# A change to a kernel

A Trainium2 kernel in raw Bass. Each change is traced through the code before it is run; then its result is given, and at the end why.

## The inputs

From the reference program:

~~~python
kernel_name = 'mk_macaron_d1_jaxref_r8_dd4d49'
~~~

The reference program's inputs, by name, type and shape:

~~~text
L0_attn_X: float32 [16, 256, 128]
L0_attn_Wq: float32 [2048, 128]
L0_attn_Wk: float32 [2048, 128]
L0_attn_Wv: float32 [2048, 128]
L0_attn_Wo: float32 [128, 2048]
L0_attn_lambda_q1: float32 [8, 128]
L0_attn_lambda_k1: float32 [8, 128]
L0_attn_lambda_q2: float32 [8, 128]
L0_attn_lambda_k2: float32 [8, 128]
L0_attn_rms_scale: float32 [256]
L0_ffn_gamma: float32 [128]
L0_ffn_wq: float32 [1024, 128]
L0_ffn_keys: float32 [8, 32, 2, 64]
L0_ffn_table_down: float32 [8192, 128]
L0_ffn_table_up: float32 [8192, 128]
~~~

## The kernel

This version passes the check below. Parts that the changes do not touch are left out, as marked.

~~~python
import math
from contextlib import ExitStack
import concourse.bass as bass
from concourse import mybir
F32 = mybir.dt.float32
BF16 = mybir.dt.bfloat16
ALU = mybir.AluOpType
ACT = mybir.ActivationFunctionType
AX = mybir.AxisListType
P = 128
HEADS = 8
DIM_HEAD = 128
KEYS = 32
EXPERTS = KEYS * KEYS
TOPK = 16
EPS = 1e-5
NORM_FLOOR = 1e-12
LAMBDA_INIT = 0.8 - 0.6 * math.exp(-0.3 * 1)
LOWEST = -3.0e38
BLOCKS = [(0, 1, 16), (1, 1, 8), (2, 2, 5), (4, 4, 3), (8, 8, 1)]
# ... lines 21 to 27 stand in the diff
    def __add__(self, k):
        return Count(self.j, self.a, self.b + k)
    def __sub__(self, k):
        return self + (-k)
    def __mul__(self, k):
        return Count(self.j, self.a * k, self.b * k)
    def odd(self):
        assert self.a % 2 == 0
        return self.b % 2
    def value(self):
        if isinstance(self.j, int):
            return self.a * self.j + self.b
        return self.j * self.a + self.b if self.a else self.b
def reach(engine, sem, count):
    v = count.value() if isinstance(count, Count) else count
    if not isinstance(v, int) or v > 0:
        engine.wait_ge(sem, v)
def build(nc, x, wq16, keysT, gamma, wq_a, wk_a, wv_a, wvT, woT, rms, lam_q, lam_k, downT, up,
# ... lines 46 to 51 left out
    with ctx:
        def sb(name, shape, dt=F32):
            return ctx.enter_context(nc.sbuf_tensor(name, shape, dt))
        def ps(name, shape):
            return ctx.enter_context(nc.psum_tensor(name, shape, F32))
        def sem(name):
            return ctx.enter_context(nc.semaphore(name))
# ... lines 59 to 63 left out
        down = sb("down", [P, EXPERTS])
        up_sb = sb("up_sb", [P, EXPERTS // P, P])
        select_f = sb("select_f", [P, EXPERTS])
        select_sb = sb("select_sb", [P, EXPERTS], BF16)
        ident_sb = sb("ident_sb", [P, P])
        ident_b = sb("ident_b", [P, P], BF16)
        ones = sb("ones", [P, P])
        wqa_sb = sb("wqa_sb", [P, 2 * HEADS, P])
        wka_sb = sb("wka_sb", [P, 2 * HEADS, P])
        wva_sb = sb("wva_sb", [P, 2 * HEADS, P])
        woT_sb = sb("woT_sb", [P, 2 * HEADS, P])
        rms_sb = sb("rms_sb", [P, 2])
        m_sb = sb("m_sb", [P, 2 * HEADS, P])
        wn_sb = sb("wn_sb", [P, HEADS, 3 * P])
        lamq_sb = sb("lamq_sb", [P, 2 * HEADS])
        lamk_sb = sb("lamk_sb", [P, 2 * HEADS])
        lam_prod = sb("lam_prod", [P, 2 * HEADS])
        lam_exp = sb("lam_exp", [P, 2, HEADS])
        neg_lam = sb("neg_lam", [P, HEADS])
        z = sb("z", [P, P])
        zT = sb("zT", [P, 2, P])
        sim = sb("sim", [P, 2, 2 * HEADS, KEYS])
        high_mid = sb("high_mid", [P, HEADS, 2, 2 * KEYS], BF16)
        rest_mid = sb("rest_mid", [P, HEADS, 2 * KEYS])
        low = sb("low", [P, HEADS, 2 * KEYS], BF16)
        high_midT = sb("high_midT", [P, 2, HEADS, P], BF16)
        lowT = sb("lowT", [P, 2, HEADS // 2, P], BF16)
        stats = sb("stats", [P, 6])
        meanvar = sb("meanvar", [P, 2])
        scale = sb("scale", [P, 3])
# ... lines 94 to 106 left out
        bias = sb("bias", [P, 2, HEADS])
        e_buf = sb("e_buf", [P, 2, EXPERTS])
        w_buf = sb("w_buf", [P, 2, EXPERTS])
        p_acc = sb("p_acc", [P, 2, EXPERTS])
        act_h = sb("act_h", [P, 2, EXPERTS])
        g_buf = sb("g_buf", [P, EXPERTS])
        gT = sb("gT", [P, EXPERTS])
# ... lines 114 to 116 left out
        ascale = sb("ascale", [P, 2])
        r_sb = sb("r_sb", [P, 2, P])
        xl = sb("xl", [P, 2, P])
        xlT = sb("xlT", [P, 2 * P])
        t_sb = sb("t_sb", [P, 4 * P])
        row_max = sb("row_max", [P, 4])
# ... lines 123 to 129 stand in the diff
        yT = sb("yT", [P, 2 * P])
        squares = sb("squares", [P, 2, 2 * P])
        sq_sum = sb("sq_sum", [P, 2])
        inv_a = sb("inv_a", [P, 2])
        inv_b = sb("inv_b", [P, 2])
        mean_sq = sb("mean_sq", [P, 2])
# ... lines 136 to 145 stand in the diff
        consts_in = sem("consts_in")
        att_w_in = sem("att_w_in")
        lam_in = sem("lam_in")
        ones_set = sem("ones_set")
        consts_b = sem("consts_b")
        w_sim_mm = sem("w_sim_mm")
        w_sim_ready = sem("w_sim_ready")
        lam_mul = sem("lam_mul")
        lam_mm = sem("lam_mm")
# ... lines 155 to 163 left out
        z_ready = sem("z_ready")
        zT_mm = sem("zT_mm")
        zT_ready = sem("zT_ready")
        sim_mm = sem("sim_mm")
        sim_ready = sem("sim_ready")
# ... lines 169 to 176 stand in the diff
        z_ln_ready = sem("z_ln_ready")
        bias_ready = sem("bias_ready")
        h_mm = sem("h_mm")
        gelu_done = sem("gelu_done")
        scores_ready = sem("scores_ready")
# ... lines 182 to 185 left out
        gT_mm = sem("gT_mm")
        gT_ready = sem("gT_ready")
        out_mm = sem("out_mm")
        x_updated = sem("x_updated")
# ... lines 190 to 193 left out
        xlT_ready = sem("xlT_ready")
        t_mm = sem("t_mm")
        t_ready = sem("t_ready")
        att_scores = sem("att_scores")
        neg_max_ready = sem("neg_max_ready")
        att_exp = sem("att_exp")
        a_ready = sem("a_ready")
        aT_mm = sem("aT_mm")
        aT_ready = sem("aT_ready")
# ... lines 203 to 208 stand in the diff
        att_added = sem("att_added")
        vector_step = sem("vector_step")
        stored = sem("stored")
        block = ctx.enter_context(nc.Block())
        def tile_of(n):
# ... lines 214 to 223 left out
        def steps_of(j):
            if isinstance(j, int):
                if j <= 0:
                    return [(k, Count(0, 0, 2 * (j + 1) + k)) for k in range(2)]
                if j >= BATCHES - 1:
                    return [(k, Count(0, 0, LAST - 3 + 2 * (j - BATCHES + 1) + k)) for k in range(2)]
            return [(k, Count(j, 4, k)) for k in range(STEPS)]
        RUNS = [(0, 1), (2, 3), (4, LAST - 4), (LAST - 3, LAST - 2), (LAST - 1, LAST)]
        def in_run(n, d):
            if not isinstance(n.j, int):
                return True
            first, last = next(run for run in RUNS if run[0] <= n.value() <= run[1])
            return first <= n.value() + d <= last
        def attention_stages(j, units):
            if isinstance(j, int) and not 0 <= j < BATCHES:
                return [[] for _ in range(units)]
            todo = [[] for _ in range(32)]
# ... lines 241 to 247 stand in the diff
            if units == 32:
                return todo
            return [todo[2 * u] + todo[2 * u + 1] for u in range(units)]
        def all_rounds(engine, one_round):
            for j in range(-1, LOOP[0]):
# ... lines 253 to 258 left out
        def _(sp):
# ... lines 260 to 262 left out
            sp.dma_start(ident_sb[:, :], ident).then_inc(consts_in, 16)
            sp.dma_start(x_all[:, 0:4, :], x[:, 0:4, :]).then_inc(x_in, 16)
            sp.dma_start(select_f[:, :], select).then_inc(consts_in, 16)
            sp.dma_start(down[:, :], downT).then_inc(tables_in, 16)
            sp.dma_start(up_sb[:, :, :], up).then_inc(tables_in, 16)
# ... lines 268 to 271 left out
            sp.dma_start(wva_sb[:, :, :], wv_a).then_inc(att_w_in, 16)
            sp.dma_start(woT_sb[:, :, :], woT).then_inc(att_w_in, 16)
            sp.dma_start(rms_sb[:, :], rms).then_inc(att_w_in, 16)
            sp.dma_start(wn_sb[:, :, 0:2 * P], wvT).then_inc(att_w_in, 16)
            sp.dma_start(x_all[:, 4:TILES, :], x[:, 4:TILES, :]).then_inc(x_in, 16)
            with sp.Fori(0, BATCHES - 2) as b:
                sp.wait_ge(x_updated, b * 4 + 8)
                sp.dma_start(out[:, bass.ds(b * 2, 2), :], x_all[:, bass.ds(b * 2, 2), :]).then_inc(stored, 16)
            for b in range(BATCHES - 2, BATCHES):
                sp.wait_ge(x_updated, LAST + 1 - 2 * (BATCHES - 1 - b))
                sp.dma_start(out[:, 2 * b:2 * b + 2, :], x_all[:, 2 * b:2 * b + 2, :]).then_inc(stored, 16)
            sp.wait_ge(stored, 16 * BATCHES)
# ... lines 284 to 293 stand in the diff
                    half = slice(q * 512, (q + 1) * 512)
                    mm(s_ps[:, h % 2, half], high_midT[:, n.odd(), h, :], select_sb[:, half],
                       start=True, stop=False)
                for q in range(2):
                    half = slice(q * 512, (q + 1) * 512)
                    last = mm(s_ps[:, h % 2, half], lowT[r:r + 64, n.odd(), h // 2, :],
                              select_sb[r:r + 64, half], start=False, stop=True)
# ... lines 301 to 382 stand in the diff
                last = mm(misc[:, g * KEYS:(g + 1) * KEYS], wq16_sb[:, p * HEADS + h, :], keys_sb[:, g, :],
                          start=True, stop=True)
# ... lines 385 to 391 stand in the diff
                          start=True, stop=True)
# ... lines 393 to 401 stand in the diff
            pe.wait_ge(consts_b, 2)
            pe.wait_ge(tables_in, 32)
            pe.wait_ge(w_sim_ready, 2)
            pe.wait_ge(lam_exped, 1)
            pe.wait_ge(m_ready, 1)
            def begin(n):
# ... lines 408 to 415 stand in the diff
                stages = attention_stages(j, UNITS * len(steps))
                if isinstance(j, int) and j == 0:
                    pe.wait_ge(n_ready, 1)
# ... lines 419 to 444 stand in the diff
        def _(act):
            go = nc.scalar.activation
            def head_exp(n, h):
                g = n * UNITS + h
                if h == 0:
                    reach(act, bias_ready, n + 1)
                reach(act, scores_ready, g + 1)
                go(e_buf[:, h % 2, :], s_ps[:, h % 2, :], ACT.Exp,
                   bias=bias[:, n.odd(), h:h + 1]).then_inc(exp_done, 1)
            def copy_zT(m):
                reach(act, zT_mm, m + 1)
                go(zT[:, m.odd(), :], misc[:, 0:P], ACT.Copy).then_inc(zT_ready, 1)
            def copy_sim(m):
                reach(act, sim_mm, m + 1)
# ... lines 459 to 473 stand in the diff
            def best_ln(m):
                reach(act, z_sum_ready, m + 1)
                go(z_ln[:, :], z_sum[:, :], ACT.Ln).then_inc(z_ln_ready, 1)
            def attention(stage, j, h):
# ... lines 478 to 527 stand in the diff
            def one_round(j):
                steps = steps_of(j)
                stages = attention_stages(j, UNITS * len(steps))
                for k, n in steps:
                    if not in_run(n, -1):
                        begin(n)
# ... lines 534 to 549 stand in the diff
                            copy_gT(n - 1)
                        if u == 4 and in_run(n, 2):
                            copy_zT(n + 2)
# ... lines 553 to 561 stand in the diff
        @block.gpsimd
        def _(pool):
            pool.memset(ones[:, :], 1.0).then_inc(ones_set, 1)
            pool.memset(minus_half[:, :], -0.5).then_inc(half_set, 1)
            pool.wait_ge(half_set, 1)
            def inverse_root(dst, src):
                return nc.gpsimd.tensor_tensor(dst, src, minus_half[:, 0:src.shape[1]], ALU.pow)
            def z_scale(m):
                reach(pool, var_ready, m + 1)
                inverse_root(scale[:, 2:3], scale[:, 1:2]).then_inc(scale_ready, 1)
            def parts(m):
                reach(pool, high_ready, m + 1)
                scores = sim[:, m.odd(), :, :].rearrange("p (h a) k -> p h (a k)", a=2)
                nc.gpsimd.tensor_tensor(rest_mid[:, :, :], scores, high_mid[:, :, 0, :],
                                        ALU.subtract).then_inc(parts_step, 1)
                nc.gpsimd.tensor_tensor(high_mid[:, :, 1, :], scores, high_mid[:, :, 0, :],
                                        ALU.subtract).then_inc(parts_step, 1)
                reach(pool, parts_step, m * 2 + 2)
                nc.gpsimd.tensor_tensor(low[:, :, :], rest_mid[:, :, :], high_mid[:, :, 1, :],
                                        ALU.subtract).then_inc(parts_ready, 1)
            def attention(stage, j, h):
                a = Count(j, HEADS, h or 0)
# ... lines 584 to 590 stand in the diff
                steps = steps_of(j)
                stages = attention_stages(j, UNITS * len(steps))
                for k, n in steps:
                    if not in_run(n, -1):
                        z_scale(n)
# ... lines 596 to 601 stand in the diff
                            reach(pool, head_added, added)
                            nc.gpsimd.tensor_tensor(p_acc[:, n.odd(), :], p_acc[:, n.odd(), :],
                                                    w_buf[:, added.odd(), :],
                                                    ALU.add).then_inc(head_added, 1)
                        if h == 2 and in_run(n, 2):
# ... lines 607 to 617 stand in the diff
        @block.vector
        def _(dve):
            v = nc.vector
            made = [0]
            def step(ins):
                ins.then_inc(vector_step, 1)
                made[0] += 1
                return made[0]
            def use(number):
                dve.wait_ge(vector_step, number)
# ... lines 628 to 635 left out
            def variance(m):
                use(step(v.bn_stats(out=stats[:, :], in_=x_rows(tile_of(m)))))
                use(step(v.bn_aggr(out=meanvar[:, :], in_=stats[:, :])))
                use(step(v.tensor_scalar(scale[:, 0:1], meanvar[:, 1:2], EPS, NORM_FLOOR ** 2 / P,
                                         ALU.add, ALU.mult)))
                v.tensor_tensor(scale[:, 1:2], meanvar[:, 1:2], scale[:, 0:1], ALU.max).then_inc(var_ready, 1)
            def normalize(m):
                reach(dve, scale_ready, m + 1)
                reach(dve, zT_mm, m)
                v.tensor_scalar(z[:, :], x_rows(tile_of(m)), meanvar[:, 0:1], scale[:, 2:3],
                                ALU.subtract, ALU.mult).then_inc(z_ready, 1)
            def sort_scores(m, heads):
                groups = [(h, p) for h in heads for p in range(2)]
                done = [step(v.max(top[:, h, p, 0:8], sim[:, m.odd(), 2 * h + p, :])) for h, p in groups]
                for i, (h, p) in enumerate(groups):
                    use(done[i])
                    done[i] = step(v.match_replace(out=rest[:, 2 * h + p, :], in_to_replace=top[:, h, p, 0:8],
                                                   in_values=sim[:, m.odd(), 2 * h + p, :], imm_value=LOWEST))
                for i, (h, p) in enumerate(groups):
                    use(done[i])
                    done[i] = step(v.max(top[:, h, p, 8:16], rest[:, 2 * h + p, :]))
                return done[-1]
            def candidates(sorted_at):
                use(sorted_at)
                at = 0
                for a0, rows, cols in BLOCKS:
# ... lines 662 to 665 left out
                    done = step(v.tensor_tensor(o, xs, ys, ALU.add))
                    at += rows * cols
                return done
            def sort_candidates(heads, made_at):
                use(made_at)
                done = [step(v.max(best[:, h, 0:8], cands[:, h, :])) for h in heads]
                for i, h in enumerate(heads):
                    use(done[i])
                    done[i] = step(v.match_replace(out=cands_a[:, h, :], in_to_replace=best[:, h, 0:8],
                                                   in_values=cands[:, h, :], imm_value=LOWEST))
                for i, h in enumerate(heads):
                    use(done[i])
                    done[i] = step(v.max(best[:, h, 8:16], cands_a[:, h, :]))
                for i, h in enumerate(heads):
                    use(done[i])
                    done[i] = step(v.match_replace(out=cands_b[:, h, :], in_to_replace=best[:, h, 8:16],
                                                   in_values=cands_a[:, h, :], imm_value=LOWEST))
                return done[-1]
            def threshold(m, sorted_at):
                use(sorted_at)
# ... lines 686 to 688 left out
                use(step(v.reduce_max(next_best[:, :], cands_b[:, :, :], AX.X)))
                use(step(v.tensor_tensor(next_best[:, :], next_best[:, :], best[:, :, TOPK - 1], ALU.add)))
                return step(v.tensor_scalar(thr[:, m.odd(), :], next_best[:, :], 0.5, None, ALU.mult))
            def sum_best(m):
                reach(dve, best_e_ready, m + 1)
                v.reduce_sum(z_sum[:, :], best_e[:, :, :], AX.X).then_inc(z_sum_ready, 1)
            def head_bias(m):
                reach(dve, z_ln_ready, m + 1)
                v.scalar_tensor_tensor(bias[:, m.odd(), :], z_ln[:, :], -1.0, best[:, :, 0],
                                       ALU.mult, ALU.subtract).then_inc(bias_ready, 1)
            def mask(n, h):
                g = n * UNITS + h
                reach(dve, exp_done, g + 1)
                if h == 0:
                    reach(dve, g_ready, n - 1)
                    dst = p_acc[:, n.odd(), :]
                else:
                    added = n * (UNITS - 1) + (h - 1)
                    reach(dve, head_added, added - 1)
                    dst = w_buf[:, added.odd(), :]
                v.scalar_tensor_tensor(dst, s_ps[:, h % 2, :], thr[:, n.odd(), h:h + 1],
                                       e_buf[:, h % 2, :], ALU.is_ge, ALU.mult).then_inc(mask_done, 1)
# ... lines 711 to 717 stand in the diff
                    reach(dve, x_updated, n - 1 if in_run(n, -1) else n)
                    done = [step(v.bn_stats(out=astats[:, q, :], in_=x_rows(j * 2 + q))) for q in range(2)]
                    for q in range(2):
                        use(done[q])
                        done[q] = step(v.bn_aggr(out=ameanvar[:, q, :], in_=astats[:, q, :]))
                    use(done[1])
                    v.tensor_scalar(avar[:, :], ameanvar[:, :, 1], EPS, None, ALU.add).then_inc(avar_ready, 1)
                elif stage == "normalize":
                    reach(dve, ascale_ready, Count(j, 1, 1))
                    reach(dve, yT_mm, a)
                    for q in range(2):
# ... lines 729 to 760 stand in the diff
                                                      ALU.mult, ALU.add)
                    last.then_inc(att_added, 1)
            dve.wait_ge(consts_in, 32)
            v.tensor_copy(select_sb[:, :], select_f[:, :]).then_inc(consts_b, 1)
            v.tensor_copy(ident_b[:, :], ident_sb[:, :]).then_inc(consts_b, 1)
            dve.wait_ge(lam_in, 32)
            v.tensor_tensor(lam_prod[:, :], lamq_sb[:, :], lamk_sb[:, :], ALU.mult).then_inc(lam_mul, 1)
            dve.wait_ge(w_sim_mm, 1)
            v.tensor_scalar(w_sim[:, :], misc[:, 0:512], gamma_sb[:, 0:1], None, ALU.mult).then_inc(w_sim_ready, 1)
            dve.wait_ge(tables_in, 32)
            v.tensor_scalar(down[:, :], down[:, :], gamma_sb[:, 0:1], None, ALU.mult).then_inc(w_sim_ready, 1)
            dve.wait_ge(lam_exped, 1)
            v.scalar_tensor_tensor(neg_lam[:, :], lam_exp[:, 1, :], -LAMBDA_INIT, lam_exp[:, 0, :],
                                   ALU.add, ALU.subtract)
            dve.wait_ge(att_w_in, 96)
            for e in range(2):
                wo_half = woT_sb[:, :, :].rearrange("p (h e) d -> p e h d", e=2)[:, e]
                last = v.tensor_scalar(wo_half, wo_half, rms_sb[:, e:e + 1], 1.0 - LAMBDA_INIT,
                                       ALU.mult, ALU.mult)
            last.then_inc(wo_scaled, 1)
            dve.wait_ge(x_in, 32)
            def begin(n):
# ... lines 783 to 785 left out
                reach(dve, sim_ready, n + 1)
# ... lines 787 to 791 left out
            def one_round(j):
                steps = steps_of(j)
                stages = attention_stages(j, UNITS * len(steps))
                for k, n in steps:
                    if k == 0:
                        reach(dve, att_added, Count(j, HEADS, 0))
                    if not in_run(n, -1):
                        begin(n)
                    more = in_run(n, 1)
# ... lines 801 to 806 stand in the diff
                                sorted_at = sort_scores(n + 1, (2 * u, 2 * u + 1))
                            elif u == 4:
                                cands_at = candidates(sorted_at)
                                sorted_at = sort_candidates(range(0, 4), cands_at)
                            elif u == 5:
                                sorted_at = sort_candidates(range(4, 8), cands_at)
                                threshold(n + 1, sorted_at)
                            elif u == 6:
                                sum_best(n + 1)
                            elif u == 7:
# ... lines 817 to 828 stand in the diff
            restart()
            all_rounds(dve, one_round)
def kernel(**inputs):
    import numpy as np
    import concourse.bacc as bacc
# ... lines 834 to 836 left out
    X = i["L0_attn_X"]
    batches, seq, d = X.shape
    tiles = batches * seq // P
    split = lambda w: w.reshape(2 * HEADS, P, -1).transpose(1, 0, 2)
    col = np.arange(EXPERTS)
    row = np.arange(KEYS)[:, None]
    select = np.concatenate([col[None] // KEYS == row, col[None] % KEYS == row] * 2).astype(np.float32)
    arrays = {
        "x": X.reshape(tiles, P, d).transpose(1, 0, 2),
# ... lines 846 to 851 left out
        "wvT": i["L0_attn_Wv"].T.reshape(P, HEADS, 2 * DIM_HEAD),
# ... lines 853 to 856 left out
        "downT": i["L0_ffn_table_down"][:EXPERTS].T,
        "up": i["L0_ffn_table_up"][:EXPERTS].reshape(EXPERTS // P, P, d).transpose(1, 0, 2),
# ... lines 859 to 869 left out
~~~

## The check

Each version is built for the chip and then run in the instruction-level simulator with its race detector on. The run must end, and the outputs must be finite and agree with the reference within bounds. A version can fail by a data race, a semaphore race, a deadlock, NaN or inf, wrong values, a read of memory that it has not written, or a refusal by the build. The simulator fills memory that was never written with NaN and refuses most reads of bytes that still belong to an earlier tile.

## Change 1, to the kernel above

~~~diff
--- before.py
+++ after.py
@@ -21,7 +21,8 @@
 CANDS = sum(r * c for _, r, c in BLOCKS)
 UNITS = 8
 STEPS = 4
-HEAD_START = [2, 5, 9, 12, 16, 19, 23, 26]
+HEAD_START = [2, 5, 8, 11, 15, 18, 21, 24]
+ATT_STAGES = 8
 class Count:
     def __init__(self, j, a, b):
         self.j, self.a, self.b = j, a, b
@@ -123,7 +124,7 @@
         neg_max = sb("neg_max", [P, 4])
         e_att = sb("e_att", [P, 4, 2 * P])
         z_att = sb("z_att", [P, 2, 2])
-        rz_att = sb("rz_att", [P, 2, 2])
+        rz_att = sb("rz_att", [P, 2, 2, 2])
         mix = sb("mix", [P, 2])
         a_att = sb("a_att", [P, 2, 2 * P])
         aT = sb("aT", [P, 2, 2 * P])
@@ -136,10 +137,10 @@
         inv_rms = sb("inv_rms", [P, 2])
         out_scale = sb("out_scale", [P, 2])
         s_ps = ps("s_ps", [P, 2, EXPERTS])
-        misc = ps("misc", [P, 1024])
+        misc = ps("misc", [P, 512])
         misc_b = misc[:, :].bitcast(BF16)
-        att_ps = ps("att_ps", [P, 2, 512])
-        bank_b, bank_a = att_ps[:, 0, :], att_ps[:, 1, :]
+        att_s = ps("att_s", [P, 2, 512])
+        att_m = ps("att_m", [P, 512])
         x_in = sem("x_in")
         sim_w_in = sem("sim_w_in")
         tables_in = sem("tables_in")
@@ -169,8 +170,10 @@
         high_ready = sem("high_ready")
         parts_step = sem("parts_step")
         parts_ready = sem("parts_ready")
-        simT_mm = sem("simT_mm")
-        simT_ready = sem("simT_ready")
+        highT_mm = sem("highT_mm")
+        highT_ready = sem("highT_ready")
+        lowT_mm = sem("lowT_mm")
+        lowT_ready = sem("lowT_ready")
         best_d_ready = sem("best_d_ready")
         best_e_ready = sem("best_e_ready")
         z_sum_ready = sem("z_sum_ready")
@@ -203,6 +206,8 @@
         yT_mm = sem("yT_mm")
         yT_ready = sem("yT_ready")
         o_mm = sem("o_mm")
+        r_mm = sem("r_mm")
+        r_ready = sem("r_ready")
         sq_ready = sem("sq_ready")
         mean_sq_ready = sem("mean_sq_ready")
         inv_rms_ready = sem("inv_rms_ready")
@@ -241,7 +246,7 @@
             todo[0].append(("variance", None))
             todo[1].append(("normalize", None))
             for h in reversed(range(HEADS)):
-                for s in range(6):
+                for s in range(ATT_STAGES):
                     todo[HEAD_START[h] + s].append((s, h))
             for at in todo:
                 at.reverse()
@@ -284,10 +289,20 @@
         @block.tensor
         def _(pe):
             mm = nc.tensor.matmul
+            misc_reader = [None]
+            att_m_reader = [None]
+            def misc_free(reader):
+                if misc_reader[0]:
+                    reach(pe, *misc_reader[0])
+                misc_reader[0] = reader
+            def att_m_free(reader):
+                if att_m_reader[0]:
+                    reach(pe, *att_m_reader[0])
+                att_m_reader[0] = reader
             def sum_scores(n, h):
                 g = n * UNITS + h
                 if h == 0:
-                    reach(pe, simT_ready, n + 1)
+                    reach(pe, lowT_ready, n + 1)
                 reach(pe, mask_done, g - 1)
                 r = 64 * (h % 2)
                 for q in range(2):
@@ -301,82 +316,94 @@
                 last.then_inc(scores_ready, 1)
             def z_transpose(m):
                 reach(pe, z_ready, m + 1)
+                misc_free((zT_ready, m + 1))
                 nc.tensor.transpose(misc[:, 0:P], z[:, :], ident_sb[:, :]).then_inc(zT_mm, 1)
             def similarities(m):
-                reach(pe, zT_ready, m + 1)
+                misc_free((sim_ready, m + 1))
                 mm(misc[:, 0:512], zT[:, m.odd(), :], w_sim[:, :], start=True, stop=True).then_inc(sim_mm, 1)
-            def parts_transpose(m, updates, sims):
+            def high_transpose(m):
                 reach(pe, parts_ready, m + 1)
-                reach(pe, x_updated, updates)
-                reach(pe, sim_ready, sims)
+                misc_free((highT_ready, m + 1))
                 for h in range(HEADS):
-                    nc.tensor.transpose(misc_b[:, 1024 + h * P:1024 + (h + 1) * P],
-                                        high_mid[:, h, :, :].rearrange("p a k -> p (a k)"), ident_b[:, :])
+                    last = nc.tensor.transpose(misc_b[:, h * P:(h + 1) * P],
+                                               high_mid[:, h, :, :].rearrange("p a k -> p (a k)"), ident_b[:, :])
+                last.then_inc(highT_mm, 1)
+            def low_transpose(m):
+                misc_free((lowT_ready, m + 1))
                 for c in range(HEADS // 2):
                     last = nc.tensor.transpose(misc_b[:, c * P:(c + 1) * P],
                                                low[:, 2 * c:2 * c + 2, :].rearrange("p a k -> p (a k)"),
                                                ident_b[:, :])
-                last.then_inc(simT_mm, 1)
-            def expert_inputs(n):
-                if in_run(n, 1):
-                    reach(pe, sim_ready, n + 2)
-                reach(pe, simT_ready, n + 1)
-                for q in range(2):
-                    last = mm(misc[:, q * 512:(q + 1) * 512], zT[:, n.odd(), :],
-                              down[:, q * 512:(q + 1) * 512], start=True, stop=True)
-                last.then_inc(h_mm, 1)
-            def g_transpose(m, gelus):
+                last.then_inc(lowT_mm, 1)
+            def expert_inputs(n, q):
+                misc_free((gelu_done, n * 2 + q + 1))
+                mm(misc[:, :], zT[:, n.odd(), :], down[:, q * 512:(q + 1) * 512],
+                   start=True, stop=True).then_inc(h_mm, 1)
+            def g_transpose(m, q):
                 reach(pe, g_ready, m + 1)
-                reach(pe, gelu_done, gelus)
-                for c in range(EXPERTS // P):
-                    last = nc.tensor.transpose(misc[:, c * P:(c + 1) * P], g_buf[:, c * P:(c + 1) * P],
-                                               ident_sb[:, :])
+                misc_free((gT_ready, m * 2 + q + 1))
+                for c in range(4):
+                    e = q * 512 + c * P
+                    last = nc.tensor.transpose(misc[:, c * P:(c + 1) * P], g_buf[:, e:e + P], ident_sb[:, :])
                 last.then_inc(gT_mm, 1)
             def expert_outputs(m):
-                reach(pe, gT_ready, m + 1)
+                misc_free((x_updated, m + 1))
                 for c in range(EXPERTS // P):
-                    last = mm(misc[:, 512:640], gT[:, c * P:(c + 1) * P], up_sb[:, c, :],
+                    last = mm(misc[:, 0:P], gT[:, c * P:(c + 1) * P], up_sb[:, c, :],
                               start=(c == 0), stop=(c == EXPERTS // P - 1))
                 last.then_inc(out_mm, 1)
             def attention(stage, j, h):
                 a = Count(j, HEADS, h or 0)
                 if stage == "normalize":
                     reach(pe, xl_ready, Count(j, 1, 1))
-                    reach(pe, sq_ready, a)
+                    att_m_reader[0] = (r_ready, a)
+                    att_m_free((xlT_ready, Count(j, 1, 1)))
                     for s in range(2):
-                        last = nc.tensor.transpose(bank_a[:, s * P:(s + 1) * P], xl[:, s, :], ident_sb[:, :])
+                        last = nc.tensor.transpose(att_m[:, s * P:(s + 1) * P], xl[:, s, :], ident_sb[:, :])
                     last.then_inc(xlT_mm, 1)
                 elif stage == 0:
                     reach(pe, xlT_ready, Count(j, 1, 1))
-                    reach(pe, sq_ready, a)
+                    att_m_free((t_ready, a + 1))
                     for b in range(2):
-                        last = mm(bank_a[:, b * 256:(b + 1) * 256], m_sb[:, 2 * h + b, :], xlT[:, :],
+                        last = mm(att_m[:, b * 256:(b + 1) * 256], m_sb[:, 2 * h + b, :], xlT[:, :],
                                   start=True, stop=True)
                     last.then_inc(t_mm, 1)
                 elif stage == 1:
                     reach(pe, t_ready, a + 1)
-                    for q, bank in enumerate((bank_b, bank_a)):
+                    reach(pe, att_exp, a)
+                    for q in range(2):
                         for b in range(2):
-                            last = mm(bank[:, b * 256:(b + 1) * 256], t_sb[:, b * 256 + q * P:b * 256 + (q + 1) * P],
-                                      xlT[:, :], start=True, stop=True)
+                            last = mm(att_s[:, q, b * 256:(b + 1) * 256],
+                                      t_sb[:, b * 256 + q * P:b * 256 + (q + 1) * P], xlT[:, :],
+                                      start=True, stop=True)
                     last.then_inc(att_scores, 1)
-                elif stage == 2:
+                elif stage == 3:
                     reach(pe, a_ready, a + 1)
+                    att_m_free((aT_ready, a + 1))
                     for k in range(2):
                         for q in range(2):
-                            last = nc.tensor.transpose(bank_b[:, k * 256 + q * P:k * 256 + (q + 1) * P],
+                            last = nc.tensor.transpose(att_m[:, k * 256 + q * P:k * 256 + (q + 1) * P],
                                                        a_att[:, q, k * P:(k + 1) * P], ident_sb[:, :])
                     last.then_inc(aT_mm, 1)
-                elif stage == 3:
+                elif stage == 4:
                     reach(pe, aT_ready, a + 1)
+                    att_m_free((yT_ready, a + 1))
                     for k in range(2):
-                        last = mm(bank_a[:, 0:256], xl[:, k, :], aT[:, k, :], start=(k == 0), stop=(k == 1))
+                        last = mm(att_m[:, 0:256], xl[:, k, :], aT[:, k, :], start=(k == 0), stop=(k == 1))
                     last.then_inc(yT_mm, 1)
+                elif stage == 5:
                     reach(pe, yT_ready, a + 1)
-                    for q, bank in enumerate((bank_b, bank_a)):
-                        last = mm(bank[:, 0:3 * P], yT[:, q * P:(q + 1) * P], wn_sb[:, h, :],
+                    att_m_free((sq_ready, a + 1))
+                    for q in range(2):
+                        last = mm(att_m[:, q * 256:(q + 1) * 256], yT[:, q * P:(q + 1) * P], wn_sb[:, h, 0:256],
                                   start=True, stop=True)
                     last.then_inc(o_mm, 1)
+                elif stage == 6:
+                    att_m_free((r_ready, a + 1))
+                    for q in range(2):
+                        last = mm(att_m[:, q * P:(q + 1) * P], yT[:, q * P:(q + 1) * P], wn_sb[:, h, 256:384],
+                                  start=True, stop=True)
+                    last.then_inc(r_mm, 1)
             pe.wait_ge(sim_w_in, 48)
             for g in range(2 * HEADS):
                 h, p = g // 2, g % 2
@@ -385,7 +412,7 @@
             last.then_inc(w_sim_mm, 1)
             pe.wait_ge(lam_mul, 1)
             pe.wait_ge(ones_set, 1)
-            mm(misc[:, 512:512 + 2 * HEADS], ones[:, :], lam_prod[:, :], start=True, stop=True).then_inc(lam_mm, 1)
+            mm(att_m[:, 0:2 * HEADS], ones[:, :], lam_prod[:, :], start=True, stop=True).then_inc(lam_mm, 1)
             pe.wait_ge(att_w_in, 96)
             for g in range(2 * HEADS):
                 last = mm(s_ps[:, g // 8, (g % 8) * P:(g % 8 + 1) * P], wqa_sb[:, g, :], wka_sb[:, g, :],
@@ -393,9 +420,8 @@
             last.then_inc(m_mm, 1)
             pe.wait_ge(wo_scaled, 1)
             for h in range(HEADS):
-                bank = (bank_a, bank_b)[h // 4]
                 for e in range(2):
-                    last = mm(bank[:, (h % 4) * P:(h % 4 + 1) * P], wva_sb[:, 2 * h + e, :],
+                    last = mm(att_s[:, h // 4, (h % 4) * P:(h % 4 + 1) * P], wva_sb[:, 2 * h + e, :],
                               woT_sb[:, 2 * h + e, :], start=(e == 0), stop=(e == 1))
             last.then_inc(n_mm, 1)
             pe.wait_ge(consts_in, 32)
@@ -408,8 +434,8 @@
                 for m in (n, n + 1):
                     z_transpose(m)
                     similarities(m)
-                    reach(pe, sim_ready, m + 1)
-                parts_transpose(n, n, n + 2)
+                high_transpose(n)
+                low_transpose(n)
                 sum_scores(n, 0)
             def one_round(j):
                 steps = steps_of(j)
@@ -419,26 +445,33 @@
                 for k, n in steps:
                     if not in_run(n, -1):
                         begin(n)
+                    misc_reader[0] = (lowT_ready, n + 1)
                     for u in range(UNITS):
                         if u < UNITS - 1:
                             sum_scores(n, u + 1)
                         elif in_run(n, 1):
                             sum_scores(n + 1, 0)
+                        for stage, h in stages[k * UNITS + u]:
+                            attention(stage, j, h)
                         if u == 0:
-                            expert_inputs(n)
+                            expert_inputs(n, 0)
+                            expert_inputs(n, 1)
                         if u == 2 and in_run(n, -1):
-                            g_transpose(n - 1, n + 1)
+                            g_transpose(n - 1, 0)
+                            g_transpose(n - 1, 1)
+                        if u == 3 and in_run(n, -1):
                             expert_outputs(n - 1)
                         if u == 4 and in_run(n, 2):
                             z_transpose(n + 2)
                         if u == 5 and in_run(n, 2):
                             similarities(n + 2)
                         if u == 5 and in_run(n, 1):
-                            parts_transpose(n + 1, n, n + 3 if in_run(n, 2) else n + 2)
-                        for stage, h in stages[k * UNITS + u]:
-                            attention(stage, j, h)
+                            high_transpose(n + 1)
+                        if u == 6 and in_run(n, 1):
+                            low_transpose(n + 1)
                     if not in_run(n, 1):
-                        g_transpose(n, n + 1)
+                        g_transpose(n, 0)
+                        g_transpose(n, 1)
                         expert_outputs(n)
             all_rounds(pe, one_round)
         @block.scalar
@@ -459,15 +492,27 @@
                 go(sim[:, m.odd(), :, :].rearrange("p g k -> p (g k)"), misc[:, 0:512],
                    ACT.Copy).then_inc(sim_ready, 1)
             def high_part(m, transposed):
-                reach(act, simT_mm, transposed)
+                reach(act, highT_mm, transposed)
                 reach(act, sim_ready, m + 1)
                 go(high_mid[:, :, 0, :], sim[:, m.odd(), :, :].rearrange("p (h a) k -> p h (a k)", a=2),
                    ACT.Copy).then_inc(high_ready, 1)
-            def copy_partsT(m):
-                reach(act, simT_mm, m + 1)
-                go(lowT[:, m.odd(), :, :].rearrange("p c t -> p (c t)"), misc_b[:, 0:512], ACT.Copy)
-                go(high_midT[:, m.odd(), :, :].rearrange("p h t -> p (h t)"), misc_b[:, 1024:2048],
-                   ACT.Copy).then_inc(simT_ready, 1)
+            def copy_highT(m):
+                reach(act, highT_mm, m + 1)
+                go(high_midT[:, m.odd(), :, :].rearrange("p h t -> p (h t)"), misc_b[:, :],
+                   ACT.Copy).then_inc(highT_ready, 1)
+            def copy_lowT(m):
+                reach(act, lowT_mm, m + 1)
+                go(lowT[:, m.odd(), :, :].rearrange("p c t -> p (c t)"), misc_b[:, 0:512],
+                   ACT.Copy).then_inc(lowT_ready, 1)
+            def gelu(n):
+                for q in range(2):
+                    reach(act, h_mm, n * 2 + q + 1)
+                    go(act_h[:, n.odd(), q * 512:(q + 1) * 512], misc[:, :], ACT.Gelu).then_inc(gelu_done, 1)
+                act.preload_act_table_set("natural_log_exp_and_others")
+            def copy_gT(m):
+                for q in range(2):
+                    reach(act, gT_mm, m * 2 + q + 1)
+                    go(gT[:, q * 512:(q + 1) * 512], misc[:, :], ACT.Copy).then_inc(gT_ready, 1)
             def best_exp(m):
                 reach(act, best_d_ready, m + 1)
                 go(best_e[:, :, :], best_d[:, :, :], ACT.Exp).then_inc(best_e_ready, 1)
@@ -478,50 +523,51 @@
                 a = Count(j, HEADS, h or 0)
                 if stage == "normalize":
                     reach(act, xlT_mm, Count(j, 1, 1))
-                    go(xlT[:, :], bank_a[:, 0:256], ACT.Copy).then_inc(xlT_ready, 1)
+                    go(xlT[:, :], att_m[:, 0:256], ACT.Copy).then_inc(xlT_ready, 1)
                 elif stage == 0:
                     reach(act, t_mm, a + 1)
-                    go(t_sb[:, :], bank_a, ACT.Copy).then_inc(t_ready, 1)
-                elif stage == 1:
+                    go(t_sb[:, :], att_m[:, :], ACT.Copy).then_inc(t_ready, 1)
+                elif stage == 2:
                     reach(act, neg_max_ready, a + 1)
-                    for q, bank in enumerate((bank_b, bank_a)):
-                        for b in range(2):
-                            c = 2 * q + b
-                            last = go(e_att[:, c, :], bank[:, b * 256:(b + 1) * 256], ACT.Exp,
-                                      bias=neg_max[:, c:c + 1], scale=DIM_HEAD ** -0.5,
-                                      accum_out=z_att[:, q, b:b + 1])
+                    for c in range(4):
+                        q, b = c // 2, c % 2
+                        last = go(e_att[:, c, :], att_s[:, q, b * 256:(b + 1) * 256], ACT.Exp,
+                                  bias=neg_max[:, c:c + 1], scale=DIM_HEAD ** -0.5,
+                                  accum_out=z_att[:, q, b:b + 1])
                     last.then_inc(att_exp, 1)
-                elif stage == 2:
+                elif stage == 3:
                     reach(act, aT_mm, a + 1)
-                    go(aT[:, :, :].rearrange("p k q -> p (k q)"), bank_b, ACT.Copy).then_inc(aT_ready, 1)
-                elif stage == 3:
+                    go(aT[:, :, :].rearrange("p k q -> p (k q)"), att_m[:, :], ACT.Copy).then_inc(aT_ready, 1)
+                elif stage == 4:
                     reach(act, yT_mm, a + 1)
-                    go(yT[:, :], bank_a[:, 0:256], ACT.Copy).then_inc(yT_ready, 1)
+                    go(yT[:, :], att_m[:, 0:256], ACT.Copy).then_inc(yT_ready, 1)
+                elif stage == 5:
                     reach(act, o_mm, a + 1)
-                    for q, bank in enumerate((bank_b, bank_a)):
-                        go(squares[:, q, :], bank[:, 0:256], ACT.Square, accum_out=sq_sum[:, q:q + 1])
+                    for q in range(2):
+                        last = go(squares[:, q, :], att_m[:, q * 256:(q + 1) * 256], ACT.Square,
+                                  accum_out=sq_sum[:, q:q + 1])
+                    last.then_inc(sq_ready, 1)
+                elif stage == 6:
+                    reach(act, r_mm, a + 1)
                     reach(act, att_added, a)
-                    go(r_sb[:, :, :], att_ps[:, :, 256:384], ACT.Copy).then_inc(sq_ready, 1)
+                    go(r_sb[:, :, :].rearrange("p q d -> p (q d)"), att_m[:, 0:256], ACT.Copy).then_inc(r_ready, 1)
             act.preload_act_table_set("natural_log_exp_and_others")
             act.wait_ge(lam_mm, 1)
-            go(lam_exp[:, :, :].rearrange("p b h -> p (b h)"), misc[:, 512:512 + 2 * HEADS],
+            go(lam_exp[:, :, :].rearrange("p b h -> p (b h)"), att_m[:, 0:2 * HEADS],
                ACT.Exp).then_inc(lam_exped, 1)
             act.wait_ge(m_mm, 1)
             go(m_sb[:, :, :].rearrange("p g d -> p (g d)"), s_ps[:, :, :].rearrange("p s e -> p (s e)"),
                ACT.Copy).then_inc(m_ready, 1)
             act.wait_ge(n_mm, 1)
-            go(wn_sb[:, 0:4, 2 * P:3 * P], bank_a.rearrange("p (h d) -> p h d", h=4), ACT.Copy)
-            go(wn_sb[:, 4:8, 2 * P:3 * P], bank_b.rearrange("p (h d) -> p h d", h=4),
+            go(wn_sb[:, :, 2 * P:3 * P], att_s[:, :, :].rearrange("p b (h d) -> p (b h) d", h=4),
                ACT.Copy).then_inc(n_ready, 1)
-            def copy_gT(m):
-                reach(act, gT_mm, m + 1)
-                go(gT[:, :], misc[:, :], ACT.Copy).then_inc(gT_ready, 1)
             def begin(n):
                 for m in (n, n + 1):
                     copy_zT(m)
                     copy_sim(m)
                 high_part(n, n)
-                copy_partsT(n)
+                copy_highT(n)
+                copy_lowT(n)
                 best_exp(n)
                 best_ln(n)
                 head_exp(n, 0)
@@ -534,16 +580,15 @@
                     for u in range(UNITS):
                         if u == 6 and in_run(n, 1):
                             best_exp(n + 1)
+                        if u < UNITS - 1:
+                            head_exp(n, u + 1)
+                        for stage, h in stages[k * UNITS + u]:
+                            attention(stage, j, h)
                         if u == 7 and in_run(n, 1):
                             best_ln(n + 1)
-                        if u < UNITS - 1:
-                            head_exp(n, u + 1)
-                        elif in_run(n, 1):
                             head_exp(n + 1, 0)
                         if u == 0:
-                            reach(act, h_mm, n + 1)
-                            go(act_h[:, n.odd(), :], misc[:, :], ACT.Gelu).then_inc(gelu_done, 1)
-                            act.preload_act_table_set("natural_log_exp_and_others")
+                            gelu(n)
                         if u == 1 and in_run(n, 1):
                             high_part(n + 1, n + 1)
                         if u == 2 and in_run(n, -1):
@@ -553,9 +598,9 @@
                         if u == 5 and in_run(n, 2):
                             copy_sim(n + 2)
                         if u == 5 and in_run(n, 1):
-                            copy_partsT(n + 1)
-                        for stage, h in stages[k * UNITS + u]:
-                            attention(stage, j, h)
+                            copy_highT(n + 1)
+                        if u == 6 and in_run(n, 1):
+                            copy_lowT(n + 1)
                     if not in_run(n, 1):
                         copy_gT(n)
             all_rounds(act, one_round)
@@ -584,7 +629,7 @@
                 if stage == "variance":
                     reach(pool, avar_ready, Count(j, 1, 1))
                     inverse_root(ascale[:, :], avar[:, :]).then_inc(ascale_ready, 1)
-                elif stage == 4:
+                elif stage == 6:
                     reach(pool, mean_sq_ready, a + 1)
                     inverse_root(inv_rms[:, :], mean_sq[:, :]).then_inc(inv_rms_ready, 1)
             def one_round(j):
@@ -596,6 +641,8 @@
                         z_scale(n + 1)
                         parts(n)
                     for h in range(UNITS):
+                        for stage, head in stages[k * UNITS + h]:
+                            attention(stage, j, head)
                         added = n * (UNITS - 1) + (h - 1)
                         if h:
                             reach(pool, mask_done, n * UNITS + h + 1)
@@ -607,11 +654,9 @@
                             z_scale(n + 2)
                         if h == 2 and in_run(n, 1):
                             parts(n + 1)
-                        for stage, head in stages[k * UNITS + h]:
-                            attention(stage, j, head)
                     reach(pool, head_added, (n + 1) * (UNITS - 1))
-                    reach(pool, gelu_done, n + 1)
-                    reach(pool, gT_mm, n)
+                    reach(pool, gelu_done, (n + 1) * 2)
+                    reach(pool, gT_mm, n * 2)
                     nc.gpsimd.tensor_tensor(g_buf[:, :], p_acc[:, n.odd(), :], act_h[:, n.odd(), :],
                                             ALU.mult).then_inc(g_ready, 1)
             all_rounds(pool, one_round)
@@ -711,7 +756,7 @@
             def finish(m):
                 reach(dve, out_mm, m + 1)
                 xt = x_rows(tile_of(m))
-                v.scalar_tensor_tensor(xt, misc[:, 512:640], 0.5, xt, ALU.mult, ALU.add).then_inc(x_updated, 1)
+                v.scalar_tensor_tensor(xt, misc[:, 0:P], 0.5, xt, ALU.mult, ALU.add).then_inc(x_updated, 1)
             def attention(stage, j, h, n):
                 a = Count(j, HEADS, h or 0)
                 if stage == "variance":
@@ -729,32 +774,31 @@
                         last = v.tensor_scalar(xl[:, q, :], x_rows(j * 2 + q), ameanvar[:, q, 0:1],
                                                ascale[:, q:q + 1], ALU.subtract, ALU.mult)
                     last.then_inc(xl_ready, 1)
-                elif stage == 1:
+                elif stage == 2:
                     reach(dve, att_scores, a + 1)
-                    for q, bank in enumerate((bank_b, bank_a)):
-                        done = step(v.reduce_max(row_max[:, 2 * q:2 * q + 2],
-                                                 bank.rearrange("p (b k) -> p b k", b=2), AX.X))
-                    use(done)
+                    use(step(v.reduce_max(row_max[:, :],
+                                          att_s[:, :, :].rearrange("p q (b k) -> p (q b) k", b=2), AX.X)))
                     v.tensor_scalar(neg_max[:, :], row_max[:, :], -DIM_HEAD ** -0.5, None,
                                     ALU.mult).then_inc(neg_max_ready, 1)
-                elif stage == 2:
+                elif stage == 3:
                     reach(dve, att_exp, a + 1)
-                    use(step(v.reciprocal(rz_att[:, :, :], z_att[:, :, :])))
+                    use(step(v.reciprocal(rz_att[:, h % 2, :, :], z_att[:, :, :])))
                     use(step(v.scalar_tensor_tensor(mix[:, :], z_att[:, :, 0], neg_lam[:, h:h + 1],
-                                                    rz_att[:, :, 1], ALU.mult, ALU.mult)))
+                                                    rz_att[:, h % 2, :, 1], ALU.mult, ALU.mult)))
                     for q in range(2):
                         last = v.scalar_tensor_tensor(a_att[:, q, :], e_att[:, 2 * q + 1, :], mix[:, q:q + 1],
                                                       e_att[:, 2 * q, :], ALU.mult, ALU.add)
                     last.then_inc(a_ready, 1)
-                elif stage == 4:
+                elif stage == 6:
                     reach(dve, sq_ready, a + 1)
-                    use(step(v.tensor_tensor(inv_a[:, :], sq_sum[:, :], rz_att[:, :, 0], ALU.mult)))
+                    use(step(v.tensor_tensor(inv_a[:, :], sq_sum[:, :], rz_att[:, h % 2, :, 0], ALU.mult)))
                     use(step(v.scalar_tensor_tensor(inv_b[:, :], inv_a[:, :], 1.0 / (2 * DIM_HEAD),
-                                                    rz_att[:, :, 0], ALU.mult, ALU.mult)))
+                                                    rz_att[:, h % 2, :, 0], ALU.mult, ALU.mult)))
                     v.tensor_scalar(mean_sq[:, :], inv_b[:, :], EPS, None, ALU.add).then_inc(mean_sq_ready, 1)
-                elif stage == 5:
+                elif stage == 7:
                     reach(dve, inv_rms_ready, a + 1)
-                    use(step(v.tensor_tensor(out_scale[:, :], inv_rms[:, :], rz_att[:, :, 0], ALU.mult)))
+                    reach(dve, r_ready, a + 1)
+                    use(step(v.tensor_tensor(out_scale[:, :], inv_rms[:, :], rz_att[:, h % 2, :, 0], ALU.mult)))
                     for q in range(2):
                         xt = x_rows(j * 2 + q)
                         last = v.scalar_tensor_tensor(xt, r_sb[:, q, :], out_scale[:, q:q + 1], xt,
@@ -801,6 +845,8 @@
                     for u in range(UNITS):
                         if u == 0 and more:
                             reach(dve, sim_ready, n + 2)
+                        for stage, h in stages[k * UNITS + u]:
+                            attention(stage, j, h, n)
                         mask(n, u)
                         if more:
                             if u < 4:
@@ -817,12 +863,10 @@
                                 head_bias(n + 1)
                         if u == 2 and in_run(n, 2):
                             variance(n + 2)
-                        if u == 4 and in_run(n, 2):
+                        if u == 3 and in_run(n, 2):
                             normalize(n + 2)
                         if u == 4 and in_run(n, -1):
                             finish(n - 1)
-                        for stage, h in stages[k * UNITS + u]:
-                            attention(stage, j, h, n)
                     if not more:
                         finish(n)
                 restart()
~~~

### Trace

1. The hunks in order.
- Constants: `HEAD_START` becomes 2,5,8,11,15,18,21,24, and `ATT_STAGES = 8`.
- `rz_att` gains a parity dimension.
- PSUM: `misc` is halved to 512 columns; `att_ps` is replaced by `att_s` (2x512) and `att_m` (512).
- Semaphores: `simT_*` splits into `highT_*` and `lowT_*`; `r_mm` and `r_ready` are new.
- PE: `misc_free` and `att_m_free` are added; the part transposes, expert inputs and g transposes are split; attention is restaged and runs before the misc work.
- ACT: copies are split, `gelu` is done in halves, attention moves earlier.
- Pool: stage 4 becomes 6, attention comes first, counts are doubled.
- DVE: `finish` reads `misc[:, 0:P]`, stages are renumbered, attention comes first, `normalize` moves to u=3.

2. Space and operands. PSUM: `s_ps` takes 4 banks, `misc` 1, `att_s` 2, `att_m` 1, so 8 in all. Every matmul output lies in one bank. `misc_b` has 1024 bf16 columns, and eight 128-column transposes end at exactly 1024. `att_s` viewed as `p (b h) d` has uniform stride 128 and shape [P,8,128], matching `wn_sb[:, :, 256:384]`. The maximum over `p (q b) k` gives [P,4], matching `row_max`. SBUF growth is 16 bytes. The last `todo` index is 24+7 = 31, in range. Operands close.

3. Does the trace-time `misc_reader` name the true last reader? Middle step n: it is set to `(lowT_ready, n + 1)`, and the last writer really was `low_transpose(n)` at u=6 of step n-1.
- u0: input half 0 waits on that; half 1 waits `gelu_done` 2n+1.
- u2: g half 0 waits `gelu_done` 2n+2; half 1 waits `gT_ready` 2n-1.
- u3: outputs wait `gT_ready` 2n, which also covers both halves of `gT` as data.
- u4: `z_transpose(n+2)` waits `x_updated` n.
- u5: similarities wait `zT_ready` n+3; `high_transpose(n+1)` waits `sim_ready` n+3.
- u6: the low transpose waits `highT_ready` n+2.

For n=0 the u2 to u4 entries are absent, so `high_transpose(1)` at u5 waits `gelu_done` 2. At a run's end the outputs leave `(x_updated, n+1)`, which the next `begin` waits on. Inside the loop the reset at each k uses a register count. The first writer after setup follows `pe.wait_ge(w_sim_ready, 2)`. The chain holds.

4. Which engine fills each count? ACT's `gelu` and `copy_gT` each increment twice per tile; PE increments `h_mm` and `gT_mm` twice. Pool waits `gelu_done` 2(n+1), and `gT_mm` 2n before rewriting `g_buf`; 2n means all tiles through n-1 are transposed. At n=0 the count is zero and `reach` skips it. Consistent.

5. Does `parts(m)` overwrite `low` while the low transpose of m-1 still reads it? `high_part` now waits only `highT_mm`, which does not cover the low transposes. But ACT ran `copy_lowT(m-1)`, which waits `lowT_mm` m, at u=6 of the step before; `high_part(m)` comes at u=1 after it, and Pool waits `high_ready` m+1. In `begin(n)` the earlier low copy also precedes. The order therefore runs PE to ACT to Pool; closed by `reach(act, lowT_mm, m + 1)`.

6. Does `sum_scores` see `high_midT`, waiting only `lowT_ready`? `low_transpose(m)` on PE waited `highT_ready` m+1 through `misc_free`, earlier on the same queue. Closed. Overwriting the same parity for tile m needs the scores of m-2 finished; they precede the transposes on PE, and the Trainium skill states that matmuls complete in program order.

7. `att_m` chain. Slot 8 holds head 0 stage 6, head 1 stage 3, head 2 stage 0, older head first after `at.reverse()`. PE writes r, then waits `r_ready` 8j+1 before the aT transposes, then `aT_ready` before t. ACT reads in the same order. Across rounds, the last `att_m` use is head 7 stage 6 at slot 30, and `normalize` seeds `(r_ready, a)` with a = 8j, exactly all earlier heads. At j=0 the previous use is the lambda product, closed by `pe.wait_ge(lam_exped, 1)`.

8. `att_s`. Setup data is read before `n_ready`, which PE waits for at j=0. Stage 1 waits `att_exp` a: the previous head's exponentials are over, and they themselves followed the maximum through `neg_max_ready`. No bank overlap among engines.

9. Single-buffered attention data.
- `rz_att`: head 0 stage 7 is at slot 9, head 2 stage 3 at slot 11; same-parity starts differ by at least 6, and 6+3 > 7.
- `sq_sum`: ACT stage 5 of head h rewrites it. DVE stage 6 of head h-1 is at the slot of head h's stage 3 or before it, and runs first; `a_ready`, then PE, then `o_mm` carries that order. In the 4-apart case it is slot 17 against 18.
- `yT`: head h stage 6 at s+6, next ACT write at s+7, after ACT waited `r_mm`.
- `r_sb`: rewritten after `reach(act, att_added, a)`; DVE reads after `r_ready`.
- `z_att`, `e_att`, `a_att`: ACT stage 3 of head h-1 waits `aT_mm`, hence `a_ready`, before stage 2 of head h. That wait also orders the next `a_att` write.
- `xl`: `normalize` waits `yT_mm` 8j.

All close.

10. Is there a wait cycle from the moved attention? At unit u PE needs only mask(u-1) for `sum_scores(u+1)`. ACT attention follows `head_exp(u+1)`, which needs those scores; DVE attention precedes mask(u); Pool attention precedes its add for u. With 16 units, one DVE unit can hold stages 2 and 3, or 6 and 7, needing ACT and Pool in the same unit. ACT gets there with mask(u-1), Pool with mask(u-1) too. At u=6 ACT's `best_exp` needs DVE's u=5 threshold. At u=7 ACT attention precedes `best_ln` and `head_exp(n+1,0)`, so `head_bias` does not stand in front of it. No cycle.

11. Misc work against DVE. `normalize(n+2)` at u=3 waits Pool's `z_scale` at h=2, which needs variance and mask(n,2) from u=2. `finish(n-1)` at u=4 needs outputs issued by PE at u=3. PE's u=4 transpose then needs that finish, but PE has already issued its u=4 attention, so DVE can reach it. Pool's `parts` at h=2 needs ACT's u=1. No cycle.

12. Values and tables. `expert_outputs` accumulates eight matmuls with one start; o and r use the same `yT` with split `wn_sb` columns. `Gelu` runs as two halves and then the set is preloaded again before any Exp. `tile_of` and `restart` are left out and unchanged; nothing in the diff alters their arguments.

13. Weighing: no fault was found on data, counts or order. The riskiest new access is Pool's write of `low` after the split of `simT_mm`, ordered through ACT by `copy_lowT`'s wait on `lowT_mm`. The forecast is a pass; what doubt remains lies in the long transitive orders.

Verdict before the run: it passes the check (chance of passing: 86 in 100).

### Result

The version passed the check.

## Why change 1 passed

A near version deadlocked:

~~~text
DeadlockException: Deadlock detected!
simulate(): machine quiescent with 16 timeline(s) still parked — deadlock:
  Core 0: ACT waits for DVE, DVE waits for ACT.
  The program has branches, so an instruction said to be still to come may never run.
  Core 0: ACT is stuck at I-3279 (EventSemaphore, just before kernel.py:485): bias_ready (Sem137) is 3 and must be >= 4. DVE I-6441 (TensorScalarPtr, kernel.py:743) would add 1, but comes 5 instructions after I-6433, where DVE is stuck; 16 more instructions would add to it.
[cut]
~~~

From that version to this one:

~~~diff
--- before.py
+++ after.py
@@ -581,12 +581,11 @@
                         if u == 6 and in_run(n, 1):
                             best_exp(n + 1)
+                        if u < UNITS - 1:
+                            head_exp(n, u + 1)
+                        for stage, h in stages[k * UNITS + u]:
+                            attention(stage, j, h)
                         if u == 7 and in_run(n, 1):
                             best_ln(n + 1)
-                        if u < UNITS - 1:
-                            head_exp(n, u + 1)
-                        elif in_run(n, 1):
                             head_exp(n + 1, 0)
-                        for stage, h in stages[k * UNITS + u]:
-                            attention(stage, j, h)
                         if u == 0:
                             gelu(n)
~~~

The place where the near version broke was the ACT order at u=7. `head_exp(n + 1, 0)` waits until `bias_ready` reaches n+2. DVE raises that count in `head_bias(n + 1)`, which it issues at u=7 after its own attention and `mask(n, u)`.

In a 16-unit round, unit 7 merges slots 14 and 15, so head 2 has stages 6 and 7 there. DVE stage 7 waits `reach(dve, r_ready, a + 1)`, raised by ACT's stage 6 of the same unit. ACT must therefore run attention before it waits for the bias. Here the attention loop stands above `best_ln(n + 1)` and `head_exp(n + 1, 0)`.

The near version had that loop below them. Its message has ACT stuck with `bias_ready` 3 where 4 is needed: `head_exp` for tile 3, issued in step 2, the first tile of a two-step round. DVE I-6441, which would add 1, lies behind the stuck I-6433. That wait is likely stage 7's `r_ready`; the message does not name it.

The rule comes from the code: an in-order queue must not wait on a partner whose earlier instruction needs something still behind that wait.

The trace in hindsight. Step 10 decided it: "At u=7 ACT attention precedes best_ln and head_exp(n+1,0)", with stages 6 and 7 sharing a 16-unit slot pair.

False words:
- Step 5, `high_part` "now waits only highT_mm": it also waits `sim_ready` m+1.
- Step 6, "waiting only `lowT_ready`": `sum_scores` also waits `mask_done` g-1.
- Step 9, the next `yT` write "at s+7": after head 3, whose successor starts 4 slots later, it is at s+8.
- Step 10, "PE needs only mask(u-1)": at u=7, `sum_scores(n + 1, 0)` also needs `lowT_ready` n+2.

None changes a conclusion.

Step 10's threshold claim rests partly on left-out lines, since the increment of `best_d_ready` is not printed. Step 12 sets `tile_of` and `restart` aside, also left out. The result settles the doubt over the long transitive orders for the simulator; a chip was not run.

To carry over. When attention work is moved within each engine's unit, check in the shortest round, where slots merge, that no engine waits on a partner's result queued behind that partner's need for work the first engine has yet to issue.
